# Vector-engine ordering in a dynamic-convolution kernel: waits for the bank evacuations and placement of the channel statistics

A Trainium2 kernel in raw Bass, reviewed for correctness before it was run.

## The reference

~~~python
import numpy as np
import jax
import jax.numpy as jnp
def _softmax(x, axis=-1):
    return jax.nn.softmax(x, axis=axis)
def _gelu(x):
    return jax.nn.gelu(x, approximate=True)
def _silu(x):
    return jax.nn.silu(x)
def _sigmoid(x):
    return jax.nn.sigmoid(x)
def _layernorm(x, axis=-1, eps=1e-5):
    m = jnp.mean(x, axis=axis, keepdims=True)
    v = jnp.var(x, axis=axis, keepdims=True)
    return (x - m) / jnp.sqrt(v + eps)
def _scatter_add(tgt, idx, src, axis=0):
    return tgt.at[idx].add(src)
def _segment_sum(src, seg, n):
    return jax.ops.segment_sum(src, seg, n)
kernel_name = 'mk_conv_preact_d1_conv_nchw256_269d1e'
def setup_inputs(seed: int = 0):
    np.random.seed(seed)
    _w = jnp.asarray
    def _rec_inputs():
        import jax
        import jax.numpy as jnp
        _gk = jax.random.key(seed)
        x = -0.0003957 + 1 * jax.random.normal(jax.random.fold_in(_gk, 1), (16, 256, 56, 56), jnp.float32)
        return x
    x = _rec_inputs()
    def _L0_conv_setup():
        import jax, jax.numpy as jnp
        import numpy as np
        from jax import lax
        key = jax.random.key(seed)
        k1, k2, k3 = jax.random.split(key, 3)
        N, Cin, H, W = (16, 256, 56, 56)
        K, Cout, ks = (4, 256, 3)
        x = jax.random.normal(k1, (N, Cin, H, W), dtype=jnp.float32)
        weight = jax.random.normal(k2, (K, Cout, Cin, ks, ks), dtype=jnp.float32)
        att_w = jax.random.normal(k3, (K, Cin), dtype=jnp.float32) * 0.02
        att_b = jnp.zeros((K,), dtype=jnp.float32)
        return {'x': x, 'weight': weight, 'att_w': att_w, 'att_b': att_b}
    _L0_conv_all = _L0_conv_setup()
    _L0_conv_in = {k: v for k, v in _L0_conv_all.items() if k in ('weight', 'att_w', 'att_b', )}
    del _L0_conv_all
    return {
        "x": x,
        "L0_conv_weight": _L0_conv_in["weight"],
        "L0_conv_att_w": _L0_conv_in["att_w"],
        "L0_conv_att_b": _L0_conv_in["att_b"],
    }
def reference(x, L0_conv_weight, L0_conv_att_w, L0_conv_att_b):
    import jax
    import jax.numpy as jnp
    def _L0_conv_ref(x, weight, att_w, att_b):
        import jax, jax.numpy as jnp
        import numpy as np
        from jax import lax
        pooled = jnp.mean(x, axis=(2, 3))
        att = jax.nn.sigmoid(pooled @ att_w.T + att_b)
        agg_w = jnp.einsum('nk,kocij->nocij', att, weight)
        def conv_one(xi, wi):
            return lax.conv_general_dilated(xi[None], wi, window_strides=(1, 1), padding=[(1, 1), (1, 1)], dimension_numbers=('NCHW', 'OIHW', 'NCHW'))[0]
        out = jax.vmap(conv_one)(x, agg_w)
        return out
    def _gn(v, G=32, eps=1e-5):
        B_, C_, H_, W_ = v.shape
        g = v.reshape(B_, G, C_ // G, H_, W_)
        m = jnp.mean(g, axis=(2, 3, 4), keepdims=True)
        s = jnp.var(g, axis=(2, 3, 4), keepdims=True)
        return ((g - m) / jnp.sqrt(s + eps)).reshape(v.shape)
    def _ln_c(v, eps=1e-6):
        m = jnp.mean(v, axis=1, keepdims=True)
        s = jnp.var(v, axis=1, keepdims=True)
        return (v - m) / jnp.sqrt(s + eps)
    def _ln_t(v, eps=1e-5):
        m = jnp.mean(v, axis=-1, keepdims=True)
        s = jnp.var(v, axis=-1, keepdims=True)
        return (v - m) / jnp.sqrt(s + eps)
    def _to_tokens(v):
        B_, C_, H_, W_ = v.shape
        return v.reshape(B_, C_, H_ * W_).transpose(0, 2, 1)
    def _from_tokens(t, like):
        B_, C_, H_, W_ = like.shape
        return t.transpose(0, 2, 1).reshape(B_, C_, H_, W_)
    x = x + _L0_conv_ref(_gn(x), L0_conv_weight, L0_conv_att_w, L0_conv_att_b)
    return x
_drawn_inputs = setup_inputs
def setup_inputs(seed=0):
    import zlib
    import numpy as np
    out = dict(_drawn_inputs(seed))
    spreads = {'L0_conv_att_b': (0.0, 0.319)}
    factors = {'L0_conv_att_w': 21.764}
    for name, (base, spread) in spreads.items():
        noise = np.random.default_rng([zlib.crc32(name.encode()), seed]).standard_normal(out[name].shape)
        drawn = base * np.exp(spread * noise) if base else spread * noise
        out[name] = jnp.asarray(drawn.astype(out[name].dtype))
    for name, factor in factors.items():
        out[name] = (out[name] * factor).astype(out[name].dtype)
    return out
~~~

## The kernel before

This version failed with a data race:

~~~text
RaceCondition: Single-core race (core 0)
READ(TB) without proper synchronization with prior op WRITE(TB) which is DVE instruction #1994, but this READ is only synchronized with DVE instructions through #1992.
Prior Instruction I-4109 : DVE TensorScalarPtr wait:S[act_took]>=271 out=[dt.float32@TB_set:[[784, 128], [1, 392]]] in=[dt.float32@pM_set+1024:[[2048, 128], [1, 392]], dt.float32@us_set+5:[[8, 128], [1, 1]], dt.float32@TB_set:[[784, 128], [1, 392]]] op0=AluOpType.mult reverse0=False op1=AluOpType.add reverse1=False apply_transpose=False is_tensor_scalar_addr=False is_scalar_tensor_tensor=True is_tensor_tensor_scan=False negate_second_output=False  update:S[dve_took]++1
Current Instruction I-4113 : DVE TensorScalarPtr wait:S[group_done]>=405 out=[dt.float32@X1_set+1624:[[6496, 128], [224, 7], [1, 56]]] in=[dt.float32@pM_set:[[2048, 128], [1, 392]], dt.float32@us_set+6:[[8, 128], [1, 1]], dt.float32@TB_set:[[784, 128], [1, 392]]] op0=AluOpType.mult reverse0=False op1=AluOpType.add reverse1=False apply_transpose=False is_tensor_scalar_addr=False is_scalar_tensor_tensor=True is_tensor_tensor_scan=False negate_second_output=False  update:S[dve_took]++1
~~~

~~~python
from contextlib import ExitStack
import concourse.bass as bass
from concourse import mybir
P = 128
N, C, H, W = 16, 256, 56, 56
K, KS = 4, 3
CT = C // P
M = 4
NC = M + KS - 1
CH = 2
CR = H // CH
TR = CR // M
U = TR * W
HP = H + 2
VW = W + 1
VROW = TR * VW + 3
GS = 8
CI = 32
JT = P // CI
TAPS = KS * P
WG = CT * KS * TAPS
EPS = 1e-5
PA, PB = 0.75, 1.5
A2, B2 = PA * PA, PB * PB
F_0, F_A, F_B = A2 * B2, 2 * A2 * (A2 - B2), 2 * B2 * (B2 - A2)
POINT = [0.0, PA, -PA, PB, -PB, None]
V_SCALE = 64.0
ATT_SCALE = 2048.0
W_TOP = 2.0 ** 14
MIX_SCALE = 2.0 ** -14
UNSCALE = 1.0 / (V_SCALE * ATT_SCALE * MIX_SCALE)
ALU = mybir.AluOpType
ACT = mybir.ActivationFunctionType
AX = mybir.AxisListType
F32 = mybir.dt.float32
F16 = mybir.dt.float16
I32 = mybir.dt.int32
ORDER = (1, 3, 2, 4, 0, 5)
SLOTS = CH * NC
GROUPS = SLOTS * CT
BANKS = 4
U_0, U_INF = F_A / F_0, F_B / PB ** 3
US = (2.0 * PA ** 3 * UNSCALE / F_A, 2.0 * UNSCALE / F_B, A2 * UNSCALE / F_A, PB * UNSCALE / F_B,
      -PA ** 3 * UNSCALE / F_A, -UNSCALE / F_B, UNSCALE / F_A, PB ** 3 * UNSCALE / F_B)
V_ITEMS = ([(0, 0, 0), (0, 0, 5)] + [(0, 1, j) for j in (1, 2, 3, 4, 0, 5)] + [(1, 0, j) for j in (1, 2, 3, 4)])
NV = len(V_ITEMS)
V_AT = {v: n for n, v in enumerate(V_ITEMS)}
U_ITEMS = ([(0, c, j) for j in (0, 5) for c in range(CT)]
           + [(1, c, j) for pair in ((1, 2), (3, 4)) for c in range(CT) for j in pair])
NU = len(U_ITEMS)
U_AT = {u: n for n, u in enumerate(U_ITEMS)}
E_ITEMS = ([("V", 0, 0, 0), ("V", 0, 0, 5)] + [("V", 0, 1, j) for j in (1, 2, 3, 4, 0, 5)]
           + [("U", 1, c, j) for c in range(CT) for j in (1, 2)] + [("V", 1, 0, 1), ("V", 1, 0, 2)]
           + [("U", 1, c, j) for c in range(CT) for j in (3, 4)] + [("V", 1, 0, 3), ("V", 1, 0, 4)])
NE = len(E_ITEMS)
E_AT = {it: n for n, it in enumerate(E_ITEMS)}
EB = 4
FIRST_NEXT = E_AT[("U", 1, 0, 1)]
PART = 512
FULL, REST = divmod(WG, PART)
assert CT == 2 and CT * REST == PART and NE % EB == 0
MIX_BANKS = 3
TAKES = CT * FULL + 1
TILE_TAKES = (FULL + 1, TAKES)
MIX_UNITS = TAKES // MIX_BANKS
def conv_kernel(nc, x, w, att_w, att_b, out):
    x_dram = x.rearrange("n (c p) h w -> n p c (h w)", p=P)
    out_dram = out.rearrange("n (c p) h w -> n p c (h w)", p=P)
    with ExitStack() as ctx:
        def sb(name, shape, dt):
            return ctx.enter_context(nc.sbuf_tensor(name, shape, dt))
        def sem(name):
            return ctx.enter_context(nc.semaphore(name))
        X = [sb(f"X{b}", [P, CT, HP, W], F32) for b in range(2)]
        Vs = sb("Vs", [P, NC, 2, CT, VROW], F16)
        Us = sb("Us", [P, NC, 2, CT, CT, KS, P], F16)
        G = sb("G", [P, CT, CT, KS, TAPS], F32)
        W32 = sb("W32", [P, CT, JT, WG], F32)
        E = sb("E", [P, EB, CT * U], F32)
        T1 = sb("T1", [P, CT * U], F32)
        T2 = sb("T2", [P, CT * U], F32)
        TA = sb("TA", [P, CT, U], F32)
        TB = sb("TB", [P, CT, U], F32)
        avg = sb("avg", [P, P], F32)
        sel = sb("sel", [P, CI], F32)
        attw = sb("attw", [P, CT, P], F32)
        attb = sb("attb", [P, 1], F32)
        nattb = sb("nattb", [P, 1], F32)
        wmax = sb("wmax", [P, CT * JT], F32)
        wtop = sb("wtop", [P, 1], F32)
        wall = sb("wall", [P, 1], F32)
        ws = sb("ws", [P, 4], F32)
        us = sb("us", [P, 8], F32)
        bn = sb("bn", [P, CT, 8, 6], F32)
        mv = sb("mv", [P, CT, 2], F32)
        nmean = sb("nmean", [P, CT], F32)
        rstd = sb("rstd", [P, CT], F32)
        shift = sb("shift", [P, CT], F32)
        off = sb("off", [P, CT], F32)
        sq = sb("sq", [P, CT], F32)
        spread = sb("spread", [P, CT], F32)
        var = sb("var", [P, CT], F32)
        std0 = sb("std0", [P, CT], F32)
        rs0 = sb("rs0", [P, CT], F32)
        quo = sb("quo", [P, CT], F32)
        std = sb("std", [P, CT], F32)
        rs1 = sb("rs1", [P, CT], F32)
        pooled = sb("pooled", [P, CT], F32)
        ex = sb("ex", [P, 1], F32)
        ex1 = sb("ex1", [P, 1], F32)
        att = sb("att", [P, 1], F32)
        D32 = sb("D32", [P, CI], F32)
        D = sb("D", [P, 2, CI], F16)
        pM = ctx.enter_context(nc.psum_tensor("pM", [P, BANKS, 512], F32))
        pG = ctx.enter_context(nc.psum_tensor("pG", [P, MIX_BANKS, PART], F32))
        pS = ctx.enter_context(nc.psum_tensor("pS", [P, 512], F32))
        W16 = W32[:, :, :, :].bitcast(F16)
        w_piece = ([W32[:, i // JT, i % JT, :] for i in range(2, CT * JT)]
                   + [X[1][:, i, 1:HP - 1, :].rearrange("p r w -> p (r w)")[:, 0:WG] for i in range(2)])
        w_in = [sem(f"w_in{i}") for i in range(CT * JT)]
        small_in = sem("small_in")
        x_in = [[sem(f"x_in{chunk}{c}") for c in range(CT)] for chunk in range(CH)]
        x_added = [[sem(f"x_added{chunk}{c}") for c in range(CT)] for chunk in range(CH)]
        stored = [[sem(f"stored{chunk}{c}") for c in range(CT)] for chunk in range(CH)]
        pads_set = sem("pads_set")
        bias_set = sem("bias_set")
        avg_set = sem("avg_set")
        pool_step = sem("pool_step")
        w_top = sem("w_top")
        w_all = sem("w_all")
        scale_set = sem("scale_set")
        w_hi = sem("w_hi")
        w_lo = sem("w_lo")
        pieces_ready = sem("pieces_ready")
        mean_ready = sem("mean_ready")
        spread_ready = sem("spread_ready")
        group_mean = sem("group_mean")
        group_var = sem("group_var")
        logits = sem("logits")
        var_ready = sem("var_ready")
        std_ready = sem("std_ready")
        pooled_ready = sem("pooled_ready")
        exp_ready = sem("exp_ready")
        att_ready = sem("att_ready")
        normed = sem("normed")
        mixed = sem("mixed")
        taps_taken = sem("taps_taken")
        e_ready = sem("e_ready")
        v_hi = sem("v_hi")
        v_lo = sem("v_lo")
        u_hi = sem("u_hi")
        u_lo = sem("u_lo")
        group_done = sem("group_done")
        act_took = sem("act_took")
        dve_took = sem("dve_took")
        dve_step = sem("dve_step")
        def rows(b, chunk, i):
            r = CR * chunk + i
            return [X[b][:, c, r:r + M * (TR - 1) + 1:M, :] for c in range(CT)]
        def out_rows(b, chunk, o, r):
            q = CR * chunk + 1 + r
            return X[b][:, o, q:q + M * (TR - 1) + 1:M, :]
        def held(b, chunk, c):
            return X[b][:, c, 1 + CR * chunk:1 + CR * (chunk + 1), :].rearrange("p r w -> p (r w)")
        def sample(ap, n):
            return ap[n] if isinstance(n, int) else ap[bass.ds(n, 1)].rearrange("n p c m -> (n p) c m")
        def tiled(ap):
            return [ap[:, c * U:(c + 1) * U].rearrange("p (t w) -> p t w", w=W) for c in range(CT)]
        def tile_rows(ap):
            return ap.rearrange("p (t w) -> p t w", w=W)
        def v_out(j, part):
            return Vs[:, j, part, :, 1:1 + TR * VW].rearrange("p c (t w) -> p c t w", w=VW)[:, :, :, 0:W]
        def v_in(j, part, c, kx):
            return Vs[:, j, part, c, kx:kx + TR * VW].rearrange("p (t w) -> p t w", w=VW)[:, :, 0:W]
        def e_buf(it):
            return E[:, E_AT[it] % EB, :]
        def e_planes(it):
            return e_buf(it).rearrange("p (c t w) -> p c t w", c=CT, w=W)
        def u_flat(j, part, c):
            return Us[:, j, part, c].rearrange("p o k n -> p o (k n)")
        def mix_part(ap, m):
            if m == FULL:
                return ap[:, :, FULL * PART:WG]
            c, at = (0, m) if m < FULL else (1, m - FULL - 1)
            return ap[:, c, PART * at:PART * (at + 1)]
        def halves(ap):
            return ap[:, 0:CT * TAPS].rearrange("p (o n) -> p o n", o=CT)
        def bank(k, o):
            return pM[:, CT * (k % 2) + o, 0:U]
        def act_takes(e, k, o):
            return e * 16 + 8 * (k // NC) + CT * (k % NC) + o + 1
        def dve_takes(e, k, o):
            return e * 16 + 8 * (k // NC) + CT * (k % NC - 2) + o + 1
        block = ctx.enter_context(nc.Block())
        @block.sync
        def _(sp):
            def load(n, b, chunk, c):
                sp.dma_start(held(b, chunk, c),
                             sample(x_dram, n)[:, c, CR * W * chunk:CR * W * (chunk + 1)]).then_inc(x_in[chunk][c], 16)
            def epoch(e, b, more):
                for chunk in range(CH):
                    for o in range(CT):
                        sp.wait_ge(x_added[chunk][o], e * 16)
                        sp.dma_start(sample(out_dram, e - 1)[:, o, CR * W * chunk:CR * W * (chunk + 1)],
                                     held(b, chunk, o)).then_inc(stored[chunk][o], 16)
                    if more:
                        for c in range(CT):
                            sp.wait_ge(stored[chunk][c], e * 16)
                            load(e + 1, b, chunk, c)
            for chunk in range(CH):
                for c in range(CT):
                    load(0, 0, chunk, c)
            sp.dma_start(attw[:, :, :], att_w.rearrange("(c p) n -> p c n", p=P)).then_inc(small_in, 16)
            sp.dma_start(attb[:, :], att_b).then_inc(small_in, 16)
            for i in range(CT * JT):
                sp.dma_start(w_piece[i], w[:, i, :]).then_inc(w_in[i], 16)
            sp.wait_ge(w_lo, CT * JT)
            for chunk in range(CH):
                for c in range(CT):
                    load(1, 1, chunk, c)
            with sp.Fori(0, (N - 2) // 2) as i:
                epoch(i * 2 + 1, 0, True)
                epoch(i * 2 + 2, 1, True)
            epoch(N - 1, 0, False)
            epoch(N, 1, False)
            for chunk in range(CH):
                for c in range(CT):
                    sp.wait_ge(stored[chunk][c], N * 16)
        @block.tensor
        def _(pe):
            def group_mean_mm(e):
                pe.wait_ge(mean_ready, e + 1)
                pe.matmul(pS[:, 0:CT], avg[:, :], mv[:, :, 0], start=True, stop=True).then_inc(group_mean, 1)
            def group_var_mm(e):
                pe.wait_ge(spread_ready, e + 1)
                pe.matmul(pS[:, CT:2 * CT], avg[:, :], spread[:, :], start=True, stop=True).then_inc(group_var, 1)
            def logits_mm(e):
                pe.wait_ge(pooled_ready, e + 1)
                for c in range(CT):
                    mm = pe.matmul(pS[:, 2 * CT:2 * CT + 1], attw[:, c, :], pooled[:, c:c + 1],
                                   start=(c == 0), stop=(c == CT - 1))
                mm.then_inc(logits, 1)
            def mix(e, u):
                if u == 0:
                    pe.wait_ge(att_ready, e + 1)
                for m in range(MIX_BANKS * u, MIX_BANKS * (u + 1)):
                    pe.wait_ge(taps_taken, e * TAKES + TAKES + m - MIX_BANKS + 1)
                    for a, b in ((0, 0), (0, 1), (1, 0)):
                        for j in range(JT):
                            dst = pG[CI * j:CI * (j + 1), m % MIX_BANKS, :]
                            if m == FULL:
                                dst = dst.rearrange("p (c n) -> p c n", c=CT)
                            mm = pe.matmul(dst, D[:, a, :], mix_part(W16[:, :, j, b * WG:(b + 1) * WG], m),
                                           start=(a == 0 and b == 0), stop=(a == 1), tile_position=(0, CI * j))
                    mm.then_inc(mixed, 1)
            def group(e, k, o):
                chunk, at = k // NC, k % NC
                j = ORDER[at]
                if o == 0:
                    if (0, chunk, j) in V_AT:
                        pe.wait_ge(v_lo, e * NV + V_AT[(0, chunk, j)] + 1)
                    else:
                        pe.wait_ge(v_lo, e * NV - NV + V_AT[(1, chunk, j)] + 1)
                    if chunk == 0 and (0, CT - 1, j) in U_AT:
                        pe.wait_ge(u_lo, e * NU + U_AT[(0, CT - 1, j)] + 1)
                    elif chunk == 0:
                        pe.wait_ge(u_lo, e * NU - NU + U_AT[(1, CT - 1, j)] + 1)
                if at < 2:
                    pe.wait_ge(dve_took, dve_takes(e, k - NC + 4, o) if chunk else dve_takes(e - 1, k - NC + 4 + SLOTS, o))
                elif at < 4:
                    pe.wait_ge(act_took, act_takes(e, k - 2, o))
                else:
                    pe.wait_ge(dve_took, dve_takes(e, k - 2, o))
                n = 0
                for c in range(CT):
                    for kx in range(KS):
                        for a, b in ((0, 0), (0, 1), (1, 0)):
                            mm = pe.matmul(tile_rows(bank(k, o)), Us[:, j, a, c, o, kx, :], v_in(j, b, c, kx),
                                           start=(at < 2 and n == 0), stop=(n == 3 * KS * CT - 1),
                                           skip_group_check=True)
                            n += 1
                mm.then_inc(group_done, 1)
            def epoch(e, more):
                for k in range(SLOTS):
                    for o in range(CT):
                        group(e, k, o)
                        if more:
                            if (k, o) == (3, 1):
                                group_mean_mm(e)
                            if (k, o) == (4, 0):
                                group_var_mm(e)
                            if (k, o) == (5, 0):
                                logits_mm(e)
                            if (6, 0) <= (k, o) <= (7, 0):
                                mix(e, CT * k + o - 12)
            def keep_clock(n):
                for _ in range(n):
                    pe.matmul(pS[:, P:P + TAPS], W16[:, 0, 0, 0:P], W16[:, 0, 0, 0:TAPS], start=True, stop=True)
            pe.sem_inc(group_done, GROUPS)
            pe.wait_ge(avg_set, 1)
            group_mean_mm(0)
            group_var_mm(0)
            pe.wait_ge(small_in, 32)
            logits_mm(0)
            for u in range(MIX_UNITS):
                pe.wait_ge(w_lo, JT if MIX_BANKS * (u + 1) <= FULL else CT * JT)
                mix(0, u)
                if u == 0:
                    keep_clock(24)
            keep_clock(16)
            pe.wait_ge(pads_set, 1)
            with pe.Fori(0, (N - 2) // 2) as i:
                epoch(i * 2 + 1, True)
                epoch(i * 2 + 2, True)
            epoch(N - 1, True)
            epoch(N, False)
        @block.vector
        def _(dve):
            steps, first = [0], [0]
            def step(e, ins):
                steps[0] += 1
                ins.then_inc(dve_step, 1)
                dve.wait_ge(dve_step, (e - 1) * STEPS + first[0] + steps[0])
            def e_free(e, it):
                m = E_AT[it] - EB
                before, of = (E_ITEMS[m], e) if m >= 0 else (E_ITEMS[m + NE], e - 1)
                if before[0] == "V":
                    dve.wait_ge(v_lo, of * NV + V_AT[before[1:]] + 1)
                else:
                    dve.wait_ge(u_lo, of * NU + U_AT[before[1:]] + 1)
                return e_buf(it)
            def temps_free(e, it):
                dve.wait_ge(e_ready, e * NE + E_AT[it])
            def combine(dst, a, scale, d):
                for c in range(CT):
                    ins = dve.scalar_tensor_tensor(out=dst[c], in0=a[c], scalar=scale, in1=d[c],
                                                   op0=ALU.mult, op1=ALU.add)
                return ins
            def v_single(e, b, it):
                _, _, chunk, j = it
                i = 0 if j == 0 else 1
                t1 = tiled(T1)
                temps_free(e, it)
                step(e, combine(t1, rows(b, chunk, i + 2), -(A2 + B2), rows(b, chunk, i + 4)))
                dst = tiled(e_free(e, it))
                combine(dst, rows(b, chunk, i), A2 * B2, t1).then_inc(e_ready, 1)
            def v_pair(e, b, it):
                kind, nxt, chunk, j = it
                q2 = B2 if j == 1 else A2
                temps_free(e, it)
                combine(tiled(T1), rows(b, chunk, 2), -q2, rows(b, chunk, 4))
                step(e, combine(tiled(T2), rows(b, chunk, 1), -q2, rows(b, chunk, 3)))
                for m in range(2):
                    dst = e_free(e, (kind, nxt, chunk, j + m))
                    dve.scalar_tensor_tensor(out=dst, in0=T2[:, :], scalar=POINT[j + m], in1=T1[:, :],
                                             op0=ALU.mult, op1=ALU.add).then_inc(e_ready, 1)
            def u_pair(e, it):
                kind, nxt, c, j = it
                p = POINT[j]
                t = (T1, T2)[c]
                temps_free(e, it)
                step(e, dve.scalar_tensor_tensor(out=halves(t), in0=G[:, c, :, 2, :], scalar=p * p,
                                                 in1=G[:, c, :, 0, :], op0=ALU.mult, op1=ALU.add))
                for m in range(2):
                    dst = halves(e_free(e, (kind, nxt, c, j + m)))
                    scale, last = (p, ALU.subtract) if j + m == 4 else (POINT[j + m], ALU.add)
                    dve.scalar_tensor_tensor(out=dst, in0=G[:, c, :, 1, :], scalar=scale, in1=halves(t),
                                             op0=ALU.mult, op1=last).then_inc(e_ready, 1)
            def u_low(e, u):
                _, c, j = u
                dve.wait_ge(u_hi, e * NU + U_AT[u] + 1)
                if j in (0, 5):
                    src, scale = G[:, c, :, 0 if j == 0 else 2, :], U_0 if j == 0 else U_INF
                else:
                    src, scale = halves(e_buf(("U", *u))), 1.0
                dve.scalar_tensor_tensor(out=u_flat(j, 1, c), in0=src, scalar=scale, in1=u_flat(j, 0, c),
                                         op0=ALU.mult, op1=ALU.subtract).then_inc(u_lo, 1)
            def stats(e, b, chunk):
                if not (isinstance(e, int) and e == 0):
                    dve.wait_ge(mean_ready, e)
                for c in range(CT):
                    dve.wait_ge(x_in[chunk][c], e * 16 + 16)
                    for q in range(4):
                        r = 1 + CR * chunk + TR * q
                        ins = dve.bn_stats(bn[:, c, 4 * chunk + q, :],
                                           X[b][:, c, r:r + TR, :].rearrange("p r w -> p (r w)"))
                return ins
            def channel_stats(e):
                dve.wait_ge(pieces_ready, e + 1)
                for c in range(CT):
                    ins = dve.bn_aggr(mv[:, c, :], bn[:, c].rearrange("p q s -> p (q s)"))
                ins.then_inc(mean_ready, 1)
            def group_shift(e):
                dve.wait_ge(group_mean, e + 1)
                step(e, dve.tensor_scalar(nmean[:, :], pS[:, 0:CT], -1.0, None, ALU.mult))
                step(e, dve.tensor_tensor(off[:, :], mv[:, :, 0], nmean[:, :], ALU.add))
                step(e, dve.tensor_tensor(sq[:, :], off[:, :], off[:, :], ALU.mult))
                dve.tensor_tensor(spread[:, :], sq[:, :], mv[:, :, 1], ALU.add).then_inc(spread_ready, 1)
            def group_variance(e):
                dve.wait_ge(group_var, e + 1)
                dve.tensor_scalar(var[:, :], pS[:, CT:2 * CT], EPS, None, ALU.add).then_inc(var_ready, 1)
            def norm_scale(e):
                dve.wait_ge(std_ready, e + 1)
                step(e, dve.reciprocal(rs0[:, :], std0[:, :]))
                step(e, dve.tensor_tensor(quo[:, :], var[:, :], rs0[:, :], ALU.mult))
                step(e, dve.tensor_tensor(std[:, :], quo[:, :], std0[:, :], ALU.add))
                step(e, dve.reciprocal(rs1[:, :], std[:, :]))
                step(e, dve.tensor_scalar(rstd[:, :], rs1[:, :], 2.0 * V_SCALE, None, ALU.mult))
                dve.tensor_tensor(shift[:, :], nmean[:, :], rstd[:, :], ALU.mult)
                dve.scalar_tensor_tensor(out=pooled[:, :], in0=off[:, :], scalar=2.0, in1=rs1[:, :],
                                         op0=ALU.mult, op1=ALU.mult).then_inc(pooled_ready, 1)
            def attention(e):
                dve.wait_ge(exp_ready, e + 1)
                step(e, dve.tensor_scalar(ex1[:, :], ex[:, :], 1.0, None, ALU.add))
                step(e, dve.reciprocal(att[:, :], ex1[:, :]))
                step(e, dve.tensor_scalar(D32[:, :], sel[:, :], att[:, 0:1], ATT_SCALE, ALU.mult, ALU.mult))
                dve.wait_ge(mixed, e * TAKES)
                step(e, dve.tensor_copy(D[:, 0, :], D32[:, :]))
                dve.tensor_tensor(D[:, 1, :], D32[:, :], D[:, 0, :], ALU.subtract).then_inc(att_ready, 1)
            def take_difference(e, k, o):
                dve.wait_ge(act_took, act_takes(e, k, o))
                dve.scalar_tensor_tensor(out=TA[:, o, :], in0=bank(k, o), scalar=us[:, 4:5], in1=TA[:, o, :],
                                         op0=ALU.mult, op1=ALU.add).then_inc(dve_took, 1)
            def take_sum(e, k, o):
                dve.wait_ge(act_took, act_takes(e, k, o))
                dve.scalar_tensor_tensor(out=TB[:, o, :], in0=bank(k, o), scalar=us[:, 5:6], in1=TB[:, o, :],
                                         op0=ALU.mult, op1=ALU.add).then_inc(dve_took, 1)
            def add_middle(e, b, k, o):
                chunk = k // NC
                dve.wait_ge(dve_took, dve_takes(e, k, o))
                for r, src, scale in ((2, TB, B2), (1, TA, 1.0 / A2)):
                    y = out_rows(b, chunk, o, r)
                    dve.scalar_tensor_tensor(out=y, in0=tile_rows(src[:, o, :]), scalar=scale, in1=y,
                                             op0=ALU.mult, op1=ALU.add)
            def take_edge(e, b, k, o):
                even = k % NC == 4
                src, col, r = (TB, 6, 0) if even else (TA, 7, M - 1)
                dve.wait_ge(group_done, e * GROUPS + CT * k + o + 1)
                dve.scalar_tensor_tensor(out=out_rows(b, k // NC, o, r), in0=tile_rows(bank(k, o)),
                                         scalar=us[:, col:col + 1], in1=tile_rows(src[:, o, :]),
                                         op0=ALU.mult, op1=ALU.add).then_inc(dve_took, 1)
            def epoch(e, b, more):
                steps[0] = 0
                v_single(e, b, ("V", 0, 0, 0))
                for c in range(CT):
                    u_low(e, (0, c, 0))
                v_single(e, b, ("V", 0, 0, 5))
                for c in range(CT):
                    u_low(e, (0, c, 5))
                if more:
                    stats(e, 1 - b, 0)
                    stats(e, 1 - b, 1).then_inc(pieces_ready, 1)
                    channel_stats(e)
                take_difference(e, 2, 0)
                take_difference(e, 2, 1)
                v_pair(e, b, ("V", 0, 1, 1))
                if more:
                    group_shift(e)
                take_sum(e, 3, 0)
                take_sum(e, 3, 1)
                if more:
                    group_variance(e)
                v_pair(e, b, ("V", 0, 1, 3))
                if more:
                    norm_scale(e)
                add_middle(e, b, 3, 0)
                add_middle(e, b, 3, 1)
                take_edge(e, b, 4, 0)
                v_single(e, b, ("V", 0, 1, 0))
                take_edge(e, b, 4, 1)
                if more:
                    attention(e)
                v_single(e, b, ("V", 0, 1, 5))
                take_edge(e, b, 5, 0)
                take_edge(e, b, 5, 1)
                if more:
                    for c in range(CT):
                        dve.wait_ge(taps_taken, (e + 1) * TAKES + TILE_TAKES[c])
                        u_pair(e, ("U", 1, c, 1))
                take_difference(e, 8, 0)
                take_difference(e, 8, 1)
                if more:
                    for c in range(CT):
                        u_low(e, (1, c, 1))
                        u_low(e, (1, c, 2))
                    dve.wait_ge(normed, e * 4 + 4)
                    v_pair(e, 1 - b, ("V", 1, 0, 1))
                take_sum(e, 9, 0)
                take_sum(e, 9, 1)
                if more:
                    for c in range(CT):
                        u_pair(e, ("U", 1, c, 3))
                take_edge(e, b, 10, 0)
                take_edge(e, b, 10, 1)
                add_middle(e, b, 9, 0)
                add_middle(e, b, 9, 1)
                if more:
                    for c in range(CT):
                        u_low(e, (1, c, 3))
                        u_low(e, (1, c, 4))
                    v_pair(e, 1 - b, ("V", 1, 0, 3))
                take_edge(e, b, 11, 0)
                take_edge(e, b, 11, 1)
                assert steps[0] == STEPS or not more, steps
            def w_max(i):
                dve.wait_ge(w_in[i], 16)
                return dve.tensor_reduce(wmax[:, i:i + 1], w_piece[i], AX.X, ALU.max, apply_absolute_value=True)
            STEPS = 24
            first[0] = STEPS
            dve.sem_inc(dve_took, 16)
            dve.sem_inc(e_ready, FIRST_NEXT)
            dve.sem_inc(u_lo, 4)
            for b in range(2):
                dve.memset(X[b][:, :, 0:1, :], 0.0)
                dve.memset(X[b][:, :, HP - 1:HP, :], 0.0)
            dve.memset(Vs[:, :, :, :, 0:VW * TR + 1:VW].rearrange("p j s c m -> p (j s c) m"), 0.0).then_inc(pads_set, 1)
            dve.wait_ge(pads_set, 1)
            stats(0, 0, 0)
            stats(0, 0, 1).then_inc(pieces_ready, 1)
            channel_stats(0)
            w_max(0)
            group_shift(0)
            group_variance(0)
            w_max(1)
            norm_scale(0)
            w_max(2)
            w_max(3)
            dve.wait_ge(avg_set, 1)
            attention(0)
            w_max(4)
            w_max(5)
            w_max(6)
            step(0, w_max(7))
            dve.tensor_reduce(wtop[:, :], wmax[:, :], AX.X, ALU.max).then_inc(w_top, 1)
            dve.wait_ge(w_all, 1)
            step(0, dve.tensor_scalar(ws[:, 0:1], wall[:, :], 2.0 ** -100, None, ALU.max))
            step(0, dve.reciprocal(ws[:, 1:2], ws[:, 0:1]))
            step(0, dve.tensor_scalar(ws[:, 2:3], ws[:, 1:2], W_TOP, None, ALU.mult))
            step(0, dve.tensor_scalar(ws[:, 2:3].bitcast(I32), ws[:, 2:3].bitcast(I32), 0x7F800000, None,
                                      ALU.bitwise_and))
            dve.reciprocal(ws[:, 3:4], ws[:, 2:3]).then_inc(scale_set, 1)
            dve.wait_ge(scale_set, 1)
            for n, scale in enumerate(US):
                dve.tensor_scalar(us[:, n:n + 1], ws[:, 3:4], scale, None, ALU.mult)
            for i in range(CT * JT):
                dve.wait_ge(w_hi, i + 1)
                dve.scalar_tensor_tensor(out=W16[:, i // JT, i % JT, WG:2 * WG], in0=w_piece[i], scalar=ws[:, 2:3],
                                         in1=W16[:, i // JT, i % JT, 0:WG], op0=ALU.mult,
                                         op1=ALU.subtract).then_inc(w_lo, 1)
            for c in range(CT):
                dve.wait_ge(taps_taken, TAKES + TILE_TAKES[c])
                u_pair(0, ("U", 1, c, 1))
            dve.wait_ge(normed, 4)
            for c in range(CT):
                u_low(0, (1, c, 1))
                u_low(0, (1, c, 2))
            v_pair(0, 0, ("V", 1, 0, 1))
            for c in range(CT):
                u_pair(0, ("U", 1, c, 3))
            for c in range(CT):
                u_low(0, (1, c, 3))
                u_low(0, (1, c, 4))
            v_pair(0, 0, ("V", 1, 0, 3))
            first[0] = steps[0]
            with dve.Fori(0, (N - 2) // 2) as i:
                epoch(i * 2 + 1, 0, True)
                epoch(i * 2 + 2, 1, True)
            epoch(N - 1, 0, True)
            epoch(N, 1, False)
        @block.scalar
        def _(act):
            def slot_done(e, k):
                act.wait_ge(group_done, e * GROUPS + CT * (k + 1))
            def v_high(e, v):
                nxt, chunk, j = v
                at = ORDER.index(j)
                if (nxt, chunk) == (0, 0):
                    slot_done(e - 1, NC + at)
                else:
                    slot_done(e, at if (nxt, chunk) == (0, 1) else NC + at)
                act.wait_ge(e_ready, e * NE + E_AT[("V", *v)] + 1)
                act.copy(v_out(j, 0), e_planes(("V", *v))).then_inc(v_hi, 1)
            def u_high(e, u):
                nxt, c, j = u
                slot_done(e if nxt else e - 1, NC + ORDER.index(j))
                if j in (0, 5):
                    act.mul(u_flat(j, 0, c), G[:, c, :, 0 if j == 0 else 2, :],
                            U_0 if j == 0 else U_INF).then_inc(u_hi, 1)
                else:
                    act.wait_ge(e_ready, e * NE + E_AT[("U", *u)] + 1)
                    act.copy(u_flat(j, 0, c), halves(e_buf(("U", *u)))).then_inc(u_hi, 1)
            def take_first(e, k, o):
                dst = (TA, TB)[k % NC]
                act.wait_ge(group_done, e * GROUPS + CT * k + o + 1)
                done = NC + 5 if k % NC == 0 else NC + 4
                act.wait_ge(dve_took, dve_takes(e - 1, done, o) if k < NC else dve_takes(e, done - NC, o))
                act.activation(dst[:, o, :], bank(k, o), ACT.Copy,
                               scale=us[:, k % NC:k % NC + 1]).then_inc(act_took, 1)
            def take_pair(e, b, k, o):
                chunk = k // NC
                act.wait_ge(group_done, e * GROUPS + CT * k + o + 1)
                act.wait_ge(e_ready, e * NE + E_AT[("V", 0, chunk, 5)] + 1)
                act.activation(out_rows(b, chunk, o, 2 if k % NC == 2 else 1), tile_rows(bank(k, o)), ACT.Copy,
                               scale=us[:, k % NC:k % NC + 1]).then_inc(act_took, 1)
            def take_taps(e, u):
                if u == 0:
                    act.wait_ge(u_lo, e * NU + U_AT[(0, CT - 1, 5)] + 1)
                for m in range(MIX_BANKS * u, MIX_BANKS * (u + 1)):
                    act.wait_ge(mixed, e * TAKES + m + 1)
                    src = pG[:, m % MIX_BANKS, :]
                    if m == FULL:
                        src = src.rearrange("p (c n) -> p c n", c=CT)
                    act.mul(mix_part(G[:, :, :, :, :].rearrange("p c o k n -> p c (o k n)"), m), src,
                            MIX_SCALE).then_inc(taps_taken, 1)
            def norm(e, b, chunk):
                act.wait_ge(pooled_ready, e + 1)
                for c in range(CT):
                    y = X[b][:, c, 1 + CR * chunk:1 + CR * (chunk + 1), :]
                    act.activation(y, y, ACT.Identity, bias=shift[:, c:c + 1],
                                   scale=rstd[:, c:c + 1]).then_inc(normed, 1)
            def root(e):
                act.wait_ge(var_ready, e + 1)
                act.activation(std0[:, :], var[:, :], ACT.Sqrt).then_inc(std_ready, 1)
            def exponential(e):
                act.wait_ge(logits, e + 1)
                act.activation(ex[:, :], pS[:, 2 * CT:2 * CT + 1], ACT.Exp, bias=nattb[:, 0:1],
                               scale=-1.0).then_inc(exp_ready, 1)
            def epoch(e, b, more):
                v_high(e, (0, 0, 0))
                for c in range(CT):
                    u_high(e, (0, c, 0))
                v_high(e, (0, 0, 5))
                for c in range(CT):
                    u_high(e, (0, c, 5))
                for k in (0, 1):
                    for o in range(CT):
                        take_first(e, k, o)
                for o in range(CT):
                    take_pair(e, b, 2, o)
                v_high(e, (0, 1, 1))
                v_high(e, (0, 1, 2))
                for o in range(CT):
                    take_pair(e, b, 3, o)
                if more:
                    root(e)
                v_high(e, (0, 1, 3))
                v_high(e, (0, 1, 4))
                if more:
                    exponential(e)
                v_high(e, (0, 1, 0))
                if more:
                    norm(e, 1 - b, 0)
                v_high(e, (0, 1, 5))
                for o in range(CT):
                    take_first(e, 6, o)
                if more:
                    take_taps(e, 0)
                    take_taps(e, 1)
                    take_taps(e, 2)
                for o in range(CT):
                    take_first(e, 7, o)
                if more:
                    norm(e, 1 - b, 1)
                    u_high(e, (1, 0, 1))
                take_pair(e, b, 8, 0)
                take_pair(e, b, 8, 1)
                if more:
                    u_high(e, (1, 0, 2))
                    u_high(e, (1, 1, 1))
                    u_high(e, (1, 1, 2))
                    v_high(e, (1, 0, 1))
                    v_high(e, (1, 0, 2))
                take_pair(e, b, 9, 0)
                take_pair(e, b, 9, 1)
                if more:
                    for c in range(CT):
                        u_high(e, (1, c, 3))
                        u_high(e, (1, c, 4))
                    v_high(e, (1, 0, 3))
                    v_high(e, (1, 0, 4))
            act.sem_inc(act_took, 16)
            act.sem_inc(v_hi, V_AT[(1, 0, 1)])
            act.sem_inc(u_hi, 4)
            act.sem_inc(taps_taken, TAKES)
            act.wait_ge(small_in, 32)
            act.mul(nattb[:, :], attb[:, :], -1.0).then_inc(bias_set, 1)
            root(0)
            act.wait_ge(bias_set, 1)
            exponential(0)
            for chunk in range(CH):
                norm(0, 0, chunk)
            act.wait_ge(scale_set, 1)
            for i in range(CT * JT):
                if i >= 2:
                    act.wait_ge(w_lo, i - 1)
                act.activation(W16[:, i // JT, i % JT, 0:WG], w_piece[i], ACT.Copy,
                               scale=ws[:, 2:3]).then_inc(w_hi, 1)
                if i == CT * JT - 2:
                    take_taps(0, 0)
            for u in range(1, MIX_UNITS):
                take_taps(0, u)
            for c in range(CT):
                u_high(0, (1, c, 1))
                u_high(0, (1, c, 2))
            v_high(0, (1, 0, 1))
            v_high(0, (1, 0, 2))
            for c in range(CT):
                u_high(0, (1, c, 3))
                u_high(0, (1, c, 4))
            v_high(0, (1, 0, 3))
            v_high(0, (1, 0, 4))
            with act.Fori(0, (N - 2) // 2) as i:
                epoch(i * 2 + 1, 0, True)
                epoch(i * 2 + 2, 1, True)
            epoch(N - 1, 0, True)
            epoch(N, 1, False)
        @block.gpsimd
        def _(pool):
            def v_low(e, v):
                pool.wait_ge(v_hi, e * NV + V_AT[v] + 1)
                pool.tensor_tensor(v_out(v[2], 1), e_planes(("V", *v)), v_out(v[2], 0),
                                   ALU.subtract).then_inc(v_lo, 1)
            def add_input(e, b, chunk, o):
                pool.wait_ge(dve_took, dve_takes(e, NC * chunk + 5, o))
                pool.dma_start(held(b, chunk, o), sample(x_dram, e - 1)[:, o, CR * W * chunk:CR * W * (chunk + 1)],
                               accum_op=ALU.add).then_inc(x_added[chunk][o], 16)
            def epoch(e, b, more):
                for v in V_ITEMS[0:7]:
                    v_low(e, v)
                for o in range(CT):
                    add_input(e, b, 0, o)
                v_low(e, V_ITEMS[7])
                if more:
                    for v in V_ITEMS[8:]:
                        v_low(e, v)
                for o in range(CT):
                    add_input(e, b, 1, o)
            pool.sem_inc(v_lo, V_AT[(1, 0, 1)])
            pool.memset(sel[:, :], 0.0).then_inc(pool_step, 1)
            pool.wait_ge(pool_step, 1)
            for k in range(K):
                pool.affine_select(out=sel[:, :], in_=sel[:, :], compare_op=ALU.not_equal, fill=1.0, base=-CI * k,
                                   pattern=[[-1, CI]], channel_multiplier=1).then_inc(pool_step, 1)
                pool.wait_ge(pool_step, k + 2)
            blocks = avg[:, :].rearrange("p (g j) -> p g j", j=GS)
            pool.memset(avg[:, :], 1.0 / GS).then_inc(pool_step, 1)
            pool.wait_ge(pool_step, K + 2)
            pool.affine_select(out=blocks, in_=blocks, compare_op=ALU.is_ge, fill=0.0, base=0,
                               pattern=[[-GS, P // GS], [0, GS]], channel_multiplier=1).then_inc(pool_step, 1)
            pool.wait_ge(pool_step, K + 3)
            pool.affine_select(out=blocks, in_=blocks, compare_op=ALU.is_ge, fill=0.0, base=GS - 1,
                               pattern=[[GS, P // GS], [0, GS]], channel_multiplier=-1).then_inc(avg_set, 1)
            pool.wait_ge(w_top, 1)
            pool.partition_all_reduce(wall[:, :], wtop[:, :], P, bass.bass_isa.ReduceOp.max).then_inc(w_all, 1)
            for v in V_ITEMS[8:]:
                v_low(0, v)
            with pool.Fori(0, (N - 2) // 2) as i:
                epoch(i * 2 + 1, 0, True)
                epoch(i * 2 + 2, 1, True)
            epoch(N - 1, 0, True)
            epoch(N, 1, False)
def kernel(x, L0_conv_weight, L0_conv_att_w, L0_conv_att_b):
    import numpy as np
    import concourse.bacc as bacc
    from concourse.bass_utils import run_bass_kernel_spmd
    nc = bacc.Bacc("TRN2", target_bir_lowering=False, num_devices=1, dynamic_dma_scratch_size=512)
    w = np.ascontiguousarray(L0_conv_weight).reshape(K, CT, P, CT, JT, CI, KS, KS)
    w = np.ascontiguousarray(w.transpose(0, 5, 3, 4, 1, 6, 7, 2)).reshape(P, CT * JT, WG)
    arrays = {
        "x_dram": np.ascontiguousarray(x),
        "w_dram": w,
        "attw_dram": np.repeat(np.ascontiguousarray(L0_conv_att_w).T, CI, axis=1),
        "attb_dram": np.repeat(np.ascontiguousarray(L0_conv_att_b), CI).reshape(P, 1),
    }
    args = [nc.dram_tensor(n, a.shape, F32, kind="ExternalInput").ap() for n, a in arrays.items()]
    args.append(nc.dram_tensor("out_dram", (N, C, H, W), F32, kind="ExternalOutput").ap())
    conv_kernel(nc, *args)
    return run_bass_kernel_spmd(nc, [arrays], core_ids=[0]).results[0]["out_dram"]
~~~

## The change

The kernel computes x plus a per-sample attention-mixed 3x3 convolution of the group-normalised x. It uses a vertical six-point transform, fp16 high/low splits and a software pipeline over 16 samples with hand-placed semaphores. This version makes each edge evacuation wait for the vector instruction that finished the `TA` or `TB` partial it reads. It also hoists the `pieces_ready` wait out of `channel_stats` and places the aggregation between the two `take_difference` calls, so that the first bank is released to the tensor engine sooner.

~~~diff
--- before.py
+++ after.py
@@ -385,9 +385,8 @@
                         ins = dve.bn_stats(bn[:, c, 4 * chunk + q, :],
                                            X[b][:, c, r:r + TR, :].rearrange("p r w -> p (r w)"))
                 return ins
             def channel_stats(e):
-                dve.wait_ge(pieces_ready, e + 1)
                 for c in range(CT):
                     ins = dve.bn_aggr(mv[:, c, :], bn[:, c].rearrange("p q s -> p (q s)"))
                 ins.then_inc(mean_ready, 1)
             def group_shift(e):
@@ -434,8 +433,9 @@
                                              op0=ALU.mult, op1=ALU.add)
             def take_edge(e, b, k, o):
                 even = k % NC == 4
                 src, col, r = (TB, 6, 0) if even else (TA, 7, M - 1)
+                dve.wait_ge(dve_took, dve_takes(e, k - 1 if even else k - 3, o))
                 dve.wait_ge(group_done, e * GROUPS + CT * k + o + 1)
                 dve.scalar_tensor_tensor(out=out_rows(b, k // NC, o, r), in0=tile_rows(bank(k, o)),
                                          scalar=us[:, col:col + 1], in1=tile_rows(src[:, o, :]),
                                          op0=ALU.mult, op1=ALU.add).then_inc(dve_took, 1)
@@ -449,10 +449,12 @@
                     u_low(e, (0, c, 5))
                 if more:
                     stats(e, 1 - b, 0)
                     stats(e, 1 - b, 1).then_inc(pieces_ready, 1)
+                    dve.wait_ge(pieces_ready, e + 1)
+                take_difference(e, 2, 0)
+                if more:
                     channel_stats(e)
-                take_difference(e, 2, 0)
                 take_difference(e, 2, 1)
                 v_pair(e, b, ("V", 0, 1, 1))
                 if more:
                     group_shift(e)
@@ -516,8 +518,9 @@
             dve.memset(Vs[:, :, :, :, 0:VW * TR + 1:VW].rearrange("p j s c m -> p (j s c) m"), 0.0).then_inc(pads_set, 1)
             dve.wait_ge(pads_set, 1)
             stats(0, 0, 0)
             stats(0, 0, 1).then_inc(pieces_ready, 1)
+            dve.wait_ge(pieces_ready, 1)
             channel_stats(0)
             w_max(0)
             group_shift(0)
             group_variance(0)
~~~

## The check

The check is the build for the chip, then a run in the instruction-level simulator with its race detector on. The run must end, and the outputs must be finite and agree with the reference within bounds. The ways it can end:

A. it passes
B. a data race: two accesses to the same memory (SBUF, PSUM or DRAM) that nothing orders, a PSUM bank conflict among them
C. a semaphore race: a wait that different increments can meet, or an increment or clear that is not ordered with a wait and can change what the wait sees
D. deadlock or hang: instructions wait on each other for ever, whether the build finds the cycle, the simulator stops, or the run times out
E. NaN or inf turns up in an output or on the way
F. wrong values: finite, but they differ from the reference by more than the check allows
G. a read of memory that was never written or still holds another tile's data, or an access out of bounds
H. the build refuses the kernel: no space, an operand or instruction that the hardware rules do not allow, or a check of the builder such as low-precision accumulation
I. the chip stops the program with an error

## The review, before the run

**Reported race, `TB` and `TA` in `take_edge`.** The failing wait was `group_done>=405`. That is 16*24 + 2*10 + 0 + 1, so e=16, k=10, o=0: the last epoch, with `more` false. There `take_sum(e, 9, ·)` is followed directly by `take_edge(e, b, 10, 0)`. In the other epochs the `u_pair` steps between them supply the order.

The only order left came through the tensor engine, whose group (10,0) waits for `dve_takes(e, 8, 0)`. That covers `take_difference(8,0)`, two instructions before the write of `TB[0]`, and matches "#1992" against "#1994".

The new line is `dve.wait_ge(dve_took, dve_takes(e, k - 1 if even else k - 3, o))`. `dve_took` starts at 16 and rises by 16 per epoch, in this order:
- (2,o) reaches 1 and 2, (3,o) 3 and 4, (4,o) 5 and 6, (5,o) 7 and 8.
- (8,o) reaches 9 and 10, (9,o) 11 and 12, (10,o) 13 and 14, (11,o) 15 and 16.

The edges at k=4, 5, 10 and 11 therefore wait for 3+o, 1+o, 11+o and 9+o. These are exactly the `take_sum` or `take_difference` on the same `o`. Each producer is earlier on the same queue, so the wait cannot hang. Only this queue increments `dve_took`, so no other increment can satisfy it.

**Rest of the last epoch, which the earlier run did not reach.**
- `take_edge(10,1)` waits for 12, the write of `TB[1]`.
- `add_middle(9,o)` waits for 11+o, which also covers the `TA` writes at 9 and 10. Its rows of X were written by `take_pair(8/9,o)`, and `take_difference` and `take_sum` already waited on `act_took` for those.
- `take_edge(11,o)` reads `TA` behind 9+o and its bank behind `group_done`.
- The accumulating DMA waits for `dve_takes(e, 11, o)`, after every write of that half. The store waits for `x_added`, and the final waits of N*16 = 256 equal 16 stores of 16.

**`bn`, `mv`, `pieces_ready`.** The wait moved to both callers: `e + 1` in the epoch and 1 before `channel_stats(0)`. It still precedes `bn_aggr` on the same engine, with only `take_difference(2,0)` between. Increments are one per sample, so the counts match. Rewriting `bn` still waits for `mean_ready >= e`. `group_shift` reads `mv` behind `group_mean`, which itself follows `mean_ready`.

**Deadlock from the reordering.** `mean_ready` now follows `take_difference(2,0)`. That needs `act_took` at e*16+5, hence group (2,0) and the ScalarE takes of slots 0 and 1. The tensor engine waits for `mean_ready` only after group (3,1), so group (2,0) is already issued. The ScalarE path needs `e_ready` for V(0,0,5), produced earlier in the vector epoch. No cycle.

**PSUM.** `pM` 4, `pG` 3 and `pS` 1 make 8 banks. Slots at ≥ 2 accumulate on purpose, with `start` only where `at < 2`. Each reuse waits for the previous reader. Nothing here changed.

**Numerics.** With U_4 negated, `TB` becomes (M3+M4)/F_B and the odd bank holds M3−M4. `TA` is PA³(M1−M2)/F_A. Rows 0 to 3 then come out right with `us[2]`, `us[3]`, `us[6]`, `us[7]` and the factors B2 and 1/A2. Mixed weights reach about 2^13 and U at most about 38,900, inside fp16. Three split products leave an error near fp32 level. The square root gets a Newton step. Shared pad columns at multiples of 57 cover kx=0 and kx=2.

**Build.** The added waits use the same expression form as those in `add_middle`. No shape or allocation changes.

The least trusted place is the tail of the final epoch, where the `more` branches and their incidental waits vanish. Every remaining read there has an explicit wait. The final comparison with the reference was also not reached before, but the algebra closes.

Chances: A 90%, B 4%, C 1%, D 1%, E 0.5%, F 2%, G 0.5%, H 0.7%, I 0.3%.

Forecast: A.

## The result

The version passed the check. It also gave the right result on a Trainium2 chip.

## Why

**The reported race.** In the failing report the current instruction waits for `group_done>=405`. That is 16*24 + 2*10 + 0 + 1, so it is `take_edge` with e=16, k=10, o=0. The prior instruction waits for `act_took>=271`, which is `act_takes(16, 9, 0)` = 256 + 8 + 6 + 0 + 1. So `take_sum(16, 9, 0)` writes `TB` and the edge reads it with no wait for that write between.

The edge was held only by the tensor engine's group (10,0), which waits for `dve_takes(e, k - 2, o)`, that is (8,0). This covers `take_difference` but not the later `take_sum`. It agrees with "only synchronized with DVE instructions through #1992" against a write by #1994.

**Why it showed at the end.** With `more` true, two `u_pair` calls stand between `take_sum(e, 9, 1)` and `take_edge(e, b, 10, 0)`. Their `step` waits on a vector instruction issued after the write of `TB`. `epoch(N, 1, False)` drops them.

**The repair.** The new line is `dve.wait_ge(dve_took, dve_takes(e, k - 1 if even else k - 3, o))`. For k=10 at e=16 it asks for 267 when o=0 and 268 when o=1, the counts reached by `take_sum(9, 0)` and `take_sum(9, 1)`. Both are earlier on the same queue, so the wait must be met. `dve_took` starts at 16 and gains 16 per epoch in code order, so no other increment can supply those values early.

By the code the wait is needed only there. At k=4 and 5, a `step` or an `add_middle` wait already follows the writer. At k=11, `add_middle(e, b, 9, o)` has waited past the `TA` writes. This was not tried apart.

A small slip would leave the fault. If the even edge also used `k - 3`, k=10 would wait for `dve_takes(e, 7, o)`, which is e*16 + 7 + o. `take_edge(5, ·)` already reaches that, long before the write of `TB`. With `k - 2` it would wait for 265 + o, which repeats what the tensor engine already guarantees.

**The moved statistics.** `dve.wait_ge(pieces_ready, e + 1)` in the epoch and `dve.wait_ge(pieces_ready, 1)` in the prologue still precede every `bn_aggr`. The last `bn_stats` carries the increment, so `bn` is complete. The next overwrite of `bn` waits for `mean_ready` at e.

**No cycle from the move.** `channel_stats(e)` now follows `take_difference(e, 2, 0)`. That instruction needs the ScalarE take of (2,0), which needs tensor group (2,0). In tensor order that group comes before `group_mean_mm(e)`, issued after group (3,1). So up to `channel_stats(e)` the vector engine needs nothing that lies behind that sample's `mean_ready`.

Had `channel_stats` been placed after `take_edge(e, b, 4, 0)`, the kernel would hang. The vector queue would stop at `group_shift(e)`, which comes earlier and waits for `group_mean`. Even with that moved as well, the edge would wait for group (4,0), which stands after `group_mean_mm` on the tensor queue. This was not run.

**PSUM and range.** `pM`, `pG` and `pS` take 4 + 3 + 1 = 8 banks. `start=(at < 2 and n == 0)` opens each accumulation only in slots 0 and 1 of a half. Group (at < 2) waits for the edge that last read its bank. Mixed weights are at most 2^13, and 4.75 times that is 38,912, inside fp16.

**What is not settled.** No run has the wait without the move, or the move without the wait. The output error was not printed, so the margin of the pass is unknown.

## On a chip

The pass rests on the order the simulator models; here the result was also right on a Trainium2 chip, but one right run does not prove that no access is unordered. The Trainium skill's page "VectorE: DVE Perf Modes" reports measured cases in which an unsynchronised read straight after a write on the vector engine came back stale, in whole or in its last columns, while one intervening vector instruction removed the effect. `take_sum(9, 1)` stood between the racing pair in the earlier version, so that version might have looked right on a chip (not run).

## The review in hindsight

The forecast was right. The deciding step was reading `group_done>=405` as "16*24 + 2*10 + 0 + 1, so e=16, k=10, o=0", which put the race in the final epoch. From there the review saw that the ordering from `u_pair` is missing when `more` is false. It then listed the `dve_took` counts and found that the new wait names the exact writer for all four edges.

It followed the rest of the last epoch, which the earlier run had not reached, and found an explicit wait for each read there. It also checked the moved `channel_stats` for a cycle by noting that `mean_ready` is awaited only after group (3,1).

One statement was thinner than the rest. "Each reuse waits for the previous reader" for PSUM quotes no line; the three branches on `at` in the tensor engine's `group` bear it out for `pM`, and the `taps_taken` wait in `mix` for `pG`.

## What to carry to other kernels

When a loop body has optional work that the last trip omits, recheck every same-engine read after a write in that trip, because the omitted work may have held the only wait. A wait that arrives through another engine covers the writer's queue no further than the instruction that engine waited for, so compare its count with the count of the actual writer. When work that raises a semaphore is moved later, list what it now waits for, and confirm in code order that none of it lies behind that semaphore on any other queue.
